# A change to a kernel

A Trainium2 kernel in raw Bass. Each change is traced through the code before it is run; then its result is given, and at the end why.

## The inputs

The reference program's inputs, by name, type and shape:

~~~text
x: float32 [4, 64, 256, 256]
L0_conv_z: float32 [1, 256, 33]
L0_conv_Xw1: float32 [33, 64]
L0_conv_Xb1: float32 [64]
L0_conv_Xw2: float32 [64, 64]
L0_conv_Xb2: float32 [64]
L0_conv_Xw3: float32 [64, 64]
L0_conv_Xb3: float32 [64]
L0_conv_Xwo: float32 [64, 64]
L0_conv_Xfreq: float32 [1, 64]
L0_conv_Yw1: float32 [33, 64]
L0_conv_Yb1: float32 [64]
L0_conv_Yw2: float32 [64, 64]
L0_conv_Yb2: float32 [64]
L0_conv_Yw3: float32 [64, 64]
L0_conv_Yb3: float32 [64]
L0_conv_Ywo: float32 [64, 64]
L0_conv_Yfreq: float32 [1, 64]
L0_conv_bias: float32 [64]
~~~

## The kernel

This version passes the check below.

~~~python
import math
from contextlib import ExitStack
import concourse.bass as bass
from concourse import mybir
F32 = mybir.dt.float32
F32R = mybir.dt.float32r
I32 = mybir.dt.int32
ALU = mybir.AluOpType
ACT = mybir.ActivationFunctionType
AX_X = mybir.AxisListType.X
P = 128
B, C, S = 4, 64, 256
EMB, ORDER = 33, 64
HB = S // P
IMG = HB * S
STRIDE = 9
GROUPS = -(-S // STRIDE)
N_SAMPLES = -(-(B * S * S) // STRIDE)
EPS = 0.01
N_ITER = 5
GLEN = S + P
MAGIC = 1.5 * 2.0 ** 23
TWO_PI = 2 * math.pi
PI_HI = 6.28125
PI_MID = math.floor((TWO_PI - PI_HI) * 2.0 ** 21) / 2.0 ** 21
PI_LO = TWO_PI - PI_HI - PI_MID
PI_BELOW = 3.1415925
MIN_DEC = -math.log(0.01) / 1.5
MAX_DEC = -math.log(0.01) / 0.3
SWEEPS = 2
PER = B // SWEEPS
UNITS = SWEEPS * C
LAST = UNITS - 1
BLOCKS = PER * HB
XW = BLOCKS * S
GW = GROUPS * STRIDE
ZROWS = BLOCKS * GROUPS // 2
ZW = 2 * C + 1
X_SLOTS, T_SLOTS, H_SLOTS = 5, 3, 3
ROWS = P // 2
TROWS = 2
TW = TROWS * XW
SWEEP_TILES = ROWS // TROWS
TILES = SWEEPS * SWEEP_TILES
KEPT = 14
PIECES = 2
O_SLOTS = 4
MASK_COLS = 288
def conv_whiten(nc, x, first, hidden, columns, bias, out):
    g_dram = nc.dram_tensor("filters", [2 * C, GLEN], F32, kind="Internal").ap()
    y_dram = nc.dram_tensor("convolved", [SWEEPS * P, ROWS * XW], F32, kind="Internal").ap()
    with ExitStack() as ctx:
        def sb(name, shape, dt=F32):
            return ctx.enter_context(nc.sbuf_tensor(name, shape, dt))
        def sem(name):
            return ctx.enter_context(nc.semaphore(name))
        kept = sb("kept", [P, KEPT * TW])
        rounded = sb("rounded", [P, 14 * 2 * S], F32R)
        def rounded_at(k, n):
            return rounded[:, k * 2 * S:(k + 1) * 2 * S].rearrange("p (f n) -> p f n", n=n)
        t_hi = [rounded_at(k, S) for k in range(T_SLOTS)]
        t_lo = [rounded_at(3 + k, S) for k in range(T_SLOTS)]
        x_hi = [rounded_at(6 + k, S) for k in range(2)]
        x_lo = [rounded_at(8 + k, S) for k in range(2)]
        v_hi = [rounded_at(10 + k, S) for k in range(2)]
        v_lo = [rounded_at(12 + k, S) for k in range(2)]
        plain = sb("plain", [P, T_SLOTS * 2 * P + 2 * 2 * S + H_SLOTS * 2 * S])
        t_f32 = [plain[:, k * 2 * P:(k + 1) * 2 * P].rearrange("p (f n) -> p f n", n=P) for k in range(T_SLOTS)]
        at = T_SLOTS * 2 * P
        v_f32 = [plain[:, at + k * 2 * S:at + (k + 1) * 2 * S].rearrange("p (f n) -> p f n", n=S) for k in range(2)]
        at += 2 * 2 * S
        hankel = [plain[:, at + k * 2 * S:at + (k + 1) * 2 * S].rearrange("p (f n) -> p f n", n=S)
                  for k in range(H_SLOTS)]
        x_all = sb("x_all", [P, X_SLOTS * XW])
        x_sb = [x_all[:, k * XW:(k + 1) * XW] for k in range(X_SLOTS)]
        y_all = sb("y_all", [P, 2 * XW])
        y_sb = [y_all[:, k * XW:(k + 1) * XW] for k in range(2)]
        masked_all = sb("masked_all", [P, 2 * BLOCKS * GW])
        masked = [masked_all[:, k * BLOCKS * GW:(k + 1) * BLOCKS * GW].rearrange("p (i w) -> p i w", w=GW)
                  for k in range(2)]
        z_all = sb("z_all", [P, ZROWS * ZW])
        z_sb = z_all[:, :].rearrange("p (r m) -> p r m", m=ZW)
        mask = sb("mask", [P, MASK_COLS])
        bias_sb = sb("bias_sb", [P, C])
        ident = sb("ident", [P, P])
        sums, sums_first = sb("sums", [P, C + 1]), sb("sums_first", [P, C + 1])
        small = sb("small", [P, 8])
        col = sb("col", [P, 4])
        chan_i, chan, rate = sb("chan_i", [P, 1], I32), sb("chan", [P, 1]), sb("rate", [P, 1])
        arg, turns, hid, pos_f, pos, decay = (kept[:, k * S:(k + 1) * S] for k in range(6))
        pos_i = pos_f.bitcast(I32)
        filt = kept[:, 6 * S:6 * S + GLEN]
        first_sb = kept[0:EMB, 8 * S:8 * S + 2 * ORDER + S]
        w_sb = kept[:, 10 * S:10 * S + 3 * P].rearrange("p (l n) -> p l n", l=3)
        index, idx, near = (kept[:, 12 * S + k * MASK_COLS:12 * S + (k + 1) * MASK_COLS] for k in range(3))
        o_cols = (O_SLOTS - 1) * TW
        cov, sq, tm, dmat, ym0, ym1, zm0, zm1 = (z_all[:, o_cols + k * P:o_cols + (k + 1) * P] for k in range(8))
        ym, zm = (ym0, ym1), (zm0, zm1)
        ident15, ident_eps, halves, twice = (x_sb[X_SLOTS - 1][:, k * P:(k + 1) * P] for k in range(4))
        t_in = [kept[:, k * TW:(k + 1) * TW] for k in range(KEPT)]
        t_in += [rounded[:, k * TW:(k + 1) * TW].bitcast(F32) for k in range(3)] + [plain[:, 0:TW]]
        after_v = len(t_in)
        t_in += [x_all[:, k * TW:(k + 1) * TW] for k in range(2)]
        after_y = len(t_in)
        t_in += [y_all[:, 0:TW]]
        slots = len(t_in)
        t_out = [z_all[:, k * TW:(k + 1) * TW] for k in range(O_SLOTS - 1)] + [masked_all[:, 0:TW]]
        ps = ctx.enter_context(nc.psum_tensor("ps", [P, 8, S * 2], F32))
        ps_v = [ps[:, 2 * k:2 * k + 2, :] for k in range(2)]
        ps_y = [ps[:, 4 + 2 * k:6 + 2 * k, :] for k in range(2)]
        params_loaded, bias_loaded, w_zeroed = sem("params_loaded"), sem("bias_loaded"), sem("w_zeroed")
        pool_step, ident_ready = sem("pool_step"), sem("ident_ready")
        index_ready, mask_ready = sem("index_ready"), sem("mask_ready")
        pos_ready, f_mm, f_dve, f_sin = sem("pos_ready"), sem("f_mm"), sem("f_dve"), sem("f_sin")
        filt_zeroed, rate_ready = sem("filt_zeroed"), sem("rate_ready")
        decay_ready, filt_ready, filt_stored = sem("decay_ready"), sem("filt_ready"), sem("filt_stored")
        x_loaded = [sem(f"x_loaded{k}") for k in range(X_SLOTS)]
        hankel_loaded = [sem(f"hankel_loaded{k}") for k in range(H_SLOTS)]
        flipped, t_lo_done = sem("flipped"), sem("t_lo_done")
        x_hi_done, x_lo_done = sem("x_hi_done"), sem("x_lo_done")
        v_mm, v_hi_done, v_lo_done = sem("v_mm"), sem("v_hi_done"), sem("v_lo_done")
        y_mm, y_half_mm, y_done, y_half_done = sem("y_mm"), sem("y_half_mm"), sem("y_done"), sem("y_half_done")
        masked_done, z_done, z_last_done = sem("masked_done"), sem("z_done"), sem("z_last_done")
        y_stored = [sem(f"y_stored{k}") for k in range(2)]
        kept_loaded = sem("kept_loaded")
        cov_mm, cov_out = sem("cov_mm"), sem("cov_out")
        n_mm, n_dve, n_act = sem("n_mm"), sem("n_dve"), sem("n_act")
        sums_ready, d_ready = sem("sums_ready"), sem("d_ready")
        t_loaded = [sem(f"t_loaded{k}") for k in range(slots)]
        t_mm = [sem(f"t_mm{u}") for u in range(2)]
        t_act, t_dve = sem("t_act"), sem("t_dve")
        t_stored = [sem(f"t_stored{k}") for k in range(O_SLOTS)]
        def wait(eng, s, value):
            if value > 0:
                eng.wait_ge(s, value)
        def bank(t, u):
            return (t % 2) * 4 + 2 * u
        def row_block(slot, h):
            return x_sb[slot].rearrange("p (b h w) -> p b h w", b=PER, h=HB)[:, :, h, :]
        def z_of(c):
            return z_sb[:, :, 0:2 * C].rearrange("p r (j c) -> p r j c", j=2)[:, :, :, c]
        def grouped(k, lo, hi):
            return masked[k][:, lo:hi, :].rearrange("p i w -> p (i w)").rearrange("p (r j u) -> p r j u", j=2, u=STRIDE)
        def by_image(flat):
            return flat.rearrange("p (b h w) -> p b h w", h=HB, w=S)
        def mask_of(sweep, b, n):
            return bass.AP(tensor=mask, offset=7 * (PER * sweep + b), ap=[[MASK_COLS, P], [7, n], [8, HB], [1, S]])
        def masked_of(k, b, n):
            return masked[k].rearrange("p (b h) w -> p b h w", h=HB)[:, b:b + n, :, 0:S]
        half = [slice(b * IMG, (b + 1) * IMG) for b in range(PER)]
        last_y, last_x = LAST % 2, LAST % X_SLOTS
        block = ctx.enter_context(nc.Block())
        @block.sync
        def _(sp):
            sp.dma_start(first_sb, first).then_inc(params_loaded, 16)
            sp.dma_start(col[:], columns).then_inc(params_loaded, 16)
            sp.wait_ge(w_zeroed, 1)
            for k in range(2):
                h = slice(k * ORDER, (k + 1) * ORDER)
                sp.dma_start(w_sb[h, :, h], hidden[h, :].rearrange("p (l n) -> p l n", l=3)
                             ).then_inc(params_loaded, 16)
            def load_x(q):
                if q >= UNITS:
                    return
                wait(sp, y_done, q - X_SLOTS + 1)
                sp.dma_start(x_sb[q % X_SLOTS], x[q]).then_inc(x_loaded[q % X_SLOTS], 16)
            def load_hankel(q):
                if q >= UNITS:
                    return
                k = q % H_SLOTS
                wait(sp, flipped, q - H_SLOTS + 1)
                wait(sp, t_lo_done, q - H_SLOTS + 1)
                src = bass.AP(tensor=g_dram.tensor, offset=(q % C) * GLEN, ap=[[1, P], [C * GLEN, 2], [1, S]])
                sp.dma_start(hankel[k], src).then_inc(hankel_loaded[k], 16)
            def store_y(q):
                if q < 0:
                    return
                k = q % 2
                wait(sp, y_done, q + 1)
                for h in range(2):
                    dst = bass.AP(tensor=y_dram.tensor, offset=((q // C) * P + h * C + q % C) * ROWS * XW,
                                  ap=[[XW, ROWS], [1, XW]])
                    sp.dma_start(dst, y_sb[k][h * ROWS:(h + 1) * ROWS, :]).then_inc(y_stored[k], 16)
            def tile_in(t, lo, hi):
                sweep, rows = t // SWEEP_TILES, t % SWEEP_TILES
                return bass.AP(tensor=y_dram.tensor, offset=sweep * P * ROWS * XW + rows * TW + lo,
                               ap=[[ROWS * XW, P], [1, hi - lo]])
            def load_kept(q):
                n = (q - (C + 4)) // 2
                if q % 2 or not 0 <= n < KEPT * PIECES:
                    return
                w = TW // PIECES
                lo = n % PIECES * w
                for k in range(2):
                    sp.wait_ge(y_stored[k], 32 * (C // 2))
                sp.dma_start(kept[:, n * w:(n + 1) * w], tile_in(n // PIECES, lo, lo + w)).then_inc(kept_loaded, 16)
            for q in range(4):
                load_x(q)
            sp.dma_start(bias_sb[:], bias.to_broadcast([P, C])).then_inc(bias_loaded, 16)
            sp.wait_ge(filt_ready, 1)
            sp.dma_start(g_dram, filt).then_inc(filt_stored, 16)
            sp.wait_ge(filt_stored, 16)
            for q in range(5):
                load_hankel(q)
            for q in range(UNITS):
                load_x(q + 4)
                store_y(q - 1)
                load_hankel(q + 5)
                load_kept(q)
            def load_tile(t):
                sp.dma_start(t_in[t % slots], tile_in(t, 0, TW)).then_inc(t_loaded[t % slots], 16)
            def store_tile(t):
                sp.dma_start(out[t], t_out[t % O_SLOTS]).then_inc(t_stored[t % O_SLOTS], 16)
            sp.wait_ge(y_mm, UNITS)
            for t in range(KEPT, after_v):
                load_tile(t)
            store_y(LAST)
            for t in range(after_v, after_y):
                load_tile(t)
            for k in range(2):
                sp.wait_ge(y_stored[k], 32 * (UNITS // 2))
            sp.wait_ge(masked_done, LAST)
            sp.wait_ge(z_last_done, PER)
            for t in range(after_y, slots):
                load_tile(t)
            for t in range(TILES):
                if t + slots < TILES:
                    sp.wait_ge(t_mm[1], t + 1)
                    load_tile(t + slots)
                sp.wait_ge(t_act, t + 1)
                sp.wait_ge(t_dve, t + 1)
                store_tile(t)
            for k in range(O_SLOTS):
                sp.wait_ge(t_stored[k], 16 * (TILES // O_SLOTS))
        @block.gpsimd
        def _(pool):
            n_step = [0]
            def chained(ins):
                n_step[0] += 1
                ins.then_inc(pool_step, 1)
                pool.wait_ge(pool_step, n_step[0])
            def split_x(q):
                if q >= UNITS:
                    return
                k = q % 2
                wait(pool, x_hi_done, q + 1)
                nc.gpsimd.tensor_tensor(x_lo[k], row_block(q % X_SLOTS, 0), x_hi[k].bitcast(F32),
                                        ALU.subtract).then_inc(x_lo_done, 1)
            nc.gpsimd.memset(w_sb, 0.0).then_inc(w_zeroed, 1)
            nc.gpsimd.iota(pos_i, pattern=[[-1, S]], base=S - 1, channel_multiplier=0)
            chained(nc.gpsimd.iota(chan_i[:], pattern=[[0, 1]], base=0, channel_multiplier=1))
            nc.gpsimd.tensor_copy(pos, pos_i)
            nc.gpsimd.tensor_copy(chan[:], chan_i[:]).then_inc(pos_ready, 1)
            nc.gpsimd.memset(filt, 0.0).then_inc(filt_zeroed, 1)
            nc.gpsimd.memset(small[:], 0.0).then_inc(filt_zeroed, 1)
            nc.gpsimd.iota(index.bitcast(I32), pattern=[[1, MASK_COLS]], base=0,
                           channel_multiplier=S % STRIDE).then_inc(index_ready, 1)
            split_x(0)
            for k in range(2):
                nc.gpsimd.memset(masked[k][:, :, S:], 0.0)
            chained(nc.gpsimd.memset(ident[:], 0.0))
            chained(nc.gpsimd.affine_select(out=ident[:], in_=ident[:], compare_op=ALU.not_equal, fill=1.0,
                                            base=0, pattern=[[-1, P]], channel_multiplier=1))
            chained(nc.gpsimd.memset(z_sb[:, :, 2 * C:], 1.0))
            split_x(1)
            def mask_y(q):
                if q < 0:
                    return
                k = q % 2
                wait(pool, y_done, q + 1)
                wait(pool, z_done, q - 1)
                nc.gpsimd.tensor_tensor(masked_of(k, 0, PER), by_image(y_sb[k]), mask_of(q // C, 0, PER),
                                        ALU.mult).then_inc(masked_done, 1)
            for q in range(UNITS):
                split_x(q + 2)
                mask_y(q - 1)
            nc.gpsimd.tensor_scalar(ident15, ident[:], 1.5, None, ALU.mult)
            chained(nc.gpsimd.tensor_scalar(ident_eps, ident[:], EPS, None, ALU.mult))
            for k in range(2):
                nc.gpsimd.tensor_tensor(twice[:, k * C:(k + 1) * C], ident[:, 0:C], ident[:, C:P], ALU.add)
            nc.gpsimd.memset(halves, 0.5).then_inc(ident_ready, 1)
        @block.scalar
        def _(act):
            def flip(q):
                if q >= UNITS:
                    return
                k, h = q % T_SLOTS, q % H_SLOTS
                act.wait_ge(hankel_loaded[h], 16 * (q // H_SLOTS + 1))
                wait(act, y_mm, q - T_SLOTS + 1)
                nc.scalar.copy(t_f32[k], hankel[h][:, :, :P - 1:-1])
                nc.scalar.copy(t_hi[k], hankel[h][:, :, ::-1]).then_inc(flipped, 1)
            def round_x(q):
                if q >= UNITS:
                    return
                k = q % X_SLOTS
                act.wait_ge(x_loaded[k], 16 * (q // X_SLOTS + 1))
                wait(act, v_mm, q - 1)
                nc.scalar.copy(x_hi[q % 2], row_block(k, 0)).then_inc(x_hi_done, 1)
            def round_v(q):
                k = q % 2
                wait(act, v_mm, q + 1)
                wait(act, y_mm, q - 1)
                nc.scalar.copy(v_f32[k], ps_v[k][:, :, S:2 * S])
                nc.scalar.copy(v_hi[k], ps_v[k][:, :, 0:S]).then_inc(v_hi_done, 1)
            act.wait_ge(rate_ready, 1)
            nc.scalar.activation(decay, pos, ACT.Exp, scale=rate[:]).then_inc(decay_ready, 1)
            round_x(0)
            for layer in range(3):
                act.wait_ge(f_dve, layer + 1)
                nc.scalar.activation(hid, arg, ACT.Sin).then_inc(f_sin, 1)
            round_x(1)
            flip(0)
            flip(1)
            for q in range(UNITS):
                round_v(q)
                round_x(q + 2)
                flip(q + 2)
            act.wait_ge(filt_zeroed, 2)
            nc.scalar.activation(small[:, 7:8], small[:, 7:8], ACT.Sqrt)
            act.wait_ge(n_mm, 1)
            nc.scalar.activation(small[:, 1:2], ps[:, 0, 0:1], ACT.Sqrt).then_inc(n_act, 1)
            act.wait_ge(n_act, 1)
            nc.scalar.activation(small[:, 3:4], small[:, 1:2], ACT.Sqrt).then_inc(n_act, 1)
            act.wait_ge(d_ready, 1)
            for t in range(TILES):
                act.wait_ge(t_mm[0], t + 1)
                wait(act, t_stored[t % O_SLOTS], 16 * (t // O_SLOTS))
                src = ps[:, bank(t, 0):bank(t, 0) + 2, :].rearrange("p r n -> p (r n)")
                nc.scalar.activation(t_out[t % O_SLOTS][:, 0:TW // 2], src, ACT.Identity,
                                     bias=small[:, 6:7]).then_inc(t_act, 1)
        @block.vector
        def _(dve):
            step_sem = ctx.enter_context(nc.semaphore("dve_step"))
            n_step = [0]
            def chained(ins):
                n_step[0] += 1
                ins.then_inc(step_sem, 1)
                dve.wait_ge(step_sem, n_step[0])
            dve.wait_ge(pos_ready, 1)
            step = (MAX_DEC - MIN_DEC) / (C - 1)
            chained(nc.vector.tensor_scalar(rate[0:C, :], chan[0:C, :], -step, -MIN_DEC, ALU.mult, ALU.add))
            chained(nc.vector.tensor_scalar(rate[C:P, :], chan[C:P, :], -step, C * step - MIN_DEC, ALU.mult, ALU.add))
            nc.vector.tensor_scalar(rate[:], rate[:], 1.0 / (S - 1), None, ALU.mult).then_inc(rate_ready, 1)
            dve.wait_ge(params_loaded, 16 * 4)
            for layer in range(3):
                dve.wait_ge(f_mm, layer + 1)
                chained(nc.vector.tensor_scalar(arg, ps[:, 0, 0:S], col[:, layer:layer + 1], col[:, 3:4],
                                                ALU.add, ALU.mult))
                chained(nc.vector.tensor_scalar(turns, arg, 1.0 / TWO_PI, MAGIC, ALU.mult, ALU.add))
                chained(nc.vector.tensor_scalar(turns, turns, MAGIC, None, ALU.subtract))
                for part in (PI_HI, PI_MID, PI_LO):
                    chained(nc.vector.scalar_tensor_tensor(arg, turns, -part, arg, ALU.mult, ALU.add))
                nc.vector.tensor_scalar(arg, arg, PI_BELOW, -PI_BELOW, ALU.min, ALU.max).then_inc(f_dve, 1)
                if layer == 0:
                    dve.wait_ge(index_ready, 1)
                    chained(nc.vector.tensor_copy(idx, index.bitcast(I32)))
                    chained(nc.vector.tensor_scalar(near, idx, 1.0 / STRIDE, MAGIC, ALU.mult, ALU.add))
                    chained(nc.vector.tensor_scalar(near, near, MAGIC, float(STRIDE), ALU.subtract, ALU.mult))
                    chained(nc.vector.tensor_tensor(idx, idx, near, ALU.subtract))
                    nc.vector.tensor_scalar(mask[:], idx, 0.0, None, ALU.is_equal).then_inc(mask_ready, 1)
                dve.wait_ge(f_sin, layer + 1)
            dve.wait_ge(decay_ready, 1)
            chained(nc.vector.tensor_scalar(decay[0:C, :], decay[0:C, :], 1.0 / (2 * S), None, ALU.mult))
            dve.wait_ge(filt_zeroed, 1)
            dve.wait_ge(f_mm, 4)
            nc.vector.tensor_tensor(filt[:, 0:S], ps[:, 0, 0:S], decay, ALU.mult).then_inc(filt_ready, 1)
            def split_v(q):
                k = q % 2
                dve.wait_ge(v_hi_done, q + 1)
                nc.vector.tensor_tensor(v_lo[k], ps_v[k][:, :, 0:S], v_hi[k].bitcast(F32),
                                        ALU.subtract).then_inc(v_lo_done, 1)
            def split_t(q):
                if q >= UNITS:
                    return
                k, h = q % T_SLOTS, q % H_SLOTS
                wait(dve, flipped, q + 1)
                nc.vector.tensor_tensor(t_lo[k], hankel[h][:, :, ::-1], t_hi[k].bitcast(F32),
                                        ALU.subtract).then_inc(t_lo_done, 1)
            def finish_y(q):
                if q < 0:
                    return
                k = q % 2
                wait(dve, y_stored[k], 32 * (q // 2))
                wait(dve, masked_done, q - 1)
                wait(dve, y_mm, q + 1)
                nc.vector.scalar_tensor_tensor(y_sb[k], x_sb[q % X_SLOTS], bias_sb[:, q % C:q % C + 1],
                                               ps_y[k].rearrange("p a n -> p (a n)"),
                                               ALU.mult, ALU.add).then_inc(y_done, 1)
            def sum_masked(q):
                if q < 0:
                    return
                wait(dve, masked_done, q + 1)
                nc.vector.tensor_reduce(z_of(q % C), grouped(q % 2, 0, BLOCKS), AX_X, ALU.add).then_inc(z_done, 1)
            def take_sums(to, bank_of_cov):
                for k in range(2):
                    h = slice(k * C, (k + 1) * C)
                    nc.vector.tensor_copy(to[h, 0:C], ps[h, bank_of_cov, h])
                return nc.vector.tensor_copy(to[:, C:C + 1], ps[:, bank_of_cov, 2 * C:ZW])
            split_t(0)
            split_t(1)
            dve.wait_ge(bias_loaded, 16)
            for q in range(UNITS):
                split_v(q)
                finish_y(q - 1)
                split_t(q + 2)
                if q == C + 2:
                    dve.wait_ge(cov_mm, 1)
                    take_sums(sums_first, 2).then_inc(cov_out, 1)
                sum_masked(q - 2)
            def finish_half(b):
                nc.vector.scalar_tensor_tensor(y_sb[last_y][:, half[b]], x_sb[last_x][:, half[b]],
                                               bias_sb[:, C - 1:C], ps_y[last_y][:, b, :], ALU.mult, ALU.add
                                               ).then_inc(y_half_done, 1)
                dve.wait_ge(y_half_done, b + 1)
                return nc.vector.tensor_tensor(masked_of(last_y, b, 1), by_image(y_sb[last_y])[:, b:b + 1],
                                               mask_of(SWEEPS - 1, b, 1), ALU.mult)
            dve.wait_ge(y_stored[last_y], 32 * (LAST // 2))
            dve.wait_ge(masked_done, LAST - 1)
            dve.wait_ge(y_half_mm, 1)
            chained(finish_half(0))
            dve.wait_ge(y_mm, UNITS)
            finish_half(1).then_inc(y_done, 1)
            sum_masked(LAST - 1)
            dve.wait_ge(y_done, UNITS)
            for b in range(PER):
                w = ZROWS // PER
                nc.vector.tensor_reduce(z_of(C - 1)[:, b * w:(b + 1) * w, :], grouped(last_y, b * HB, (b + 1) * HB),
                                        AX_X, ALU.add).then_inc(z_last_done, 1)
            dve.wait_ge(cov_mm, 2)
            chained(take_sums(sums, 0))
            nc.vector.tensor_tensor(sums[:], sums[:], sums_first[:], ALU.add).then_inc(sums_ready, 1)
            chained(nc.vector.memset(cov, 0.0))
            dve.wait_ge(ident_ready, 1)
            dve.wait_ge(cov_mm, 3)
            for k in range(2):
                h = slice(k * C, (k + 1) * C)
                chained(nc.vector.scalar_tensor_tensor(cov[h, h], ps[h, 1, 0:C], 1.0 / N_SAMPLES,
                                                       ident_eps[h, h], ALU.mult, ALU.add))
            nc.vector.tensor_scalar(small[:, 5:6], ps[:, 1, C:C + 1], 1.0 / N_SAMPLES, None, ALU.mult)
            chained(nc.vector.tensor_tensor(sq, cov, cov, ALU.mult))
            nc.vector.tensor_reduce(small[:, 0:1], sq, AX_X, ALU.add).then_inc(n_dve, 1)
            dve.wait_ge(n_act, 1)
            chained(nc.vector.reciprocal(small[:, 2:3], small[:, 1:2]))
            nc.vector.tensor_scalar(ym[0], cov, small[:, 2:3], None, ALU.mult).then_inc(n_dve, 1)
            dve.wait_ge(n_act, 2)
            chained(nc.vector.reciprocal(small[:, 4:5], small[:, 3:4]))
            n = 1
            for it in range(N_ITER):
                if it == 0:
                    nc.vector.scalar_tensor_tensor(tm, ym[0], -0.5, ident15, ALU.mult, ALU.add
                                                   ).then_inc(n_dve, 1)
                else:
                    n += 1
                    dve.wait_ge(n_mm, n)
                    nc.vector.scalar_tensor_tensor(tm, ps[:, 1, 0:P], -0.5, ident15, ALU.mult, ALU.add
                                                   ).then_inc(n_dve, 1)
                a = (it + 1) % 2
                if it < N_ITER - 1:
                    n += 1
                    dve.wait_ge(n_mm, n)
                    nc.vector.tensor_copy(ym[a], ps[:, 2, 0:P])
                    nc.vector.tensor_copy(zm[a], ps[:, 3, 0:P]).then_inc(n_dve, 1)
                else:
                    n += 1
                    dve.wait_ge(n_mm, n)
                    nc.vector.tensor_scalar(dmat, ps[:, 3, 0:P], small[:, 4:5], None, ALU.mult).then_inc(n_dve, 1)
            dve.wait_ge(n_mm, n + 1)
            nc.vector.tensor_scalar(small[:, 6:7], ps[:, 1, 0:1], -1.0, None, ALU.mult).then_inc(d_ready, 1)
            dve.wait_ge(d_ready, 1)
            for t in range(TILES):
                dve.wait_ge(t_mm[1], t + 1)
                wait(dve, t_stored[t % O_SLOTS], 16 * (t // O_SLOTS))
                src = ps[:, bank(t, 1):bank(t, 1) + 2, :].rearrange("p r n -> p (r n)")
                nc.vector.tensor_scalar(t_out[t % O_SLOTS][:, TW // 2:TW], src, small[:, 6:7], None, ALU.add
                                        ).then_inc(t_dve, 1)
        @block.tensor
        def _(pe):
            mm = nc.tensor.matmul
            pe.wait_ge(params_loaded, 16 * 4)
            mm(ps[:, 0, 0:S], first_sb[:, 0:2 * ORDER], first_sb[:, 2 * ORDER:], start=True, stop=True
               ).then_inc(f_mm, 1)
            for layer in range(3):
                pe.wait_ge(f_sin, layer + 1)
                mm(ps[:, 0, 0:S], w_sb[:, layer, :], hid, start=True, stop=True).then_inc(f_mm, 1)
            pe.wait_ge(filt_ready, 1)
            def toeplitz(o, hi, lo, block1, k, f, b):
                for m in range(HB):
                    cols = slice(m * P, (m + 1) * P)
                    wide = o[:, b, m * S:(m + 1) * S]
                    mm(wide, hi[:, b, cols], t_hi[k][:, f, :], start=True, stop=False)
                    mm(wide, hi[:, b, cols], t_lo[k][:, f, :], start=False, stop=False)
                    mm(wide, lo[:, b, cols], t_hi[k][:, f, :], start=False, stop=False)
                    last = mm(o[:, b, m * S + P:(m + 1) * S], block1[:, b, cols], t_f32[k][:, f, :],
                              start=False, stop=True)
                return last
            def make_v(q):
                if q >= UNITS:
                    return
                pe.wait_ge(x_lo_done, q + 1)
                pe.wait_ge(t_lo_done, q + 1)
                wait(pe, v_lo_done, q - 1)
                for b in range(PER):
                    last = toeplitz(ps_v[q % 2], x_hi[q % 2], x_lo[q % 2], row_block(q % X_SLOTS, 1),
                                    q % T_SLOTS, 0, b)
                last.then_inc(v_mm, 1)
            def make_y(q):
                pe.wait_ge(v_lo_done, q + 1)
                wait(pe, y_done, q - 1)
                for b in range(PER):
                    last = toeplitz(ps_y[q % 2], v_hi[q % 2], v_lo[q % 2], v_f32[q % 2], q % T_SLOTS, 1, b)
                    if q == LAST and b == 0:
                        last.then_inc(y_half_mm, 1)
                last.then_inc(y_mm, 1)
            def covariance(bank_of_cov, rows):
                for r in rows:
                    last = mm(ps[:, bank_of_cov, 0:ZW], z_sb[:, r, 0:2 * C], z_sb[:, r, :],
                              start=(r == 0), stop=(r == ZROWS - 1))
                return last
            make_v(0)
            for q in range(UNITS):
                if q == C + 2:
                    pe.wait_ge(z_done, C)
                    covariance(2, range(ZROWS)).then_inc(cov_mm, 1)
                    make_y(q)
                    pe.wait_ge(cov_out, 1)
                    make_v(q + 1)
                    continue
                make_v(q + 1)
                make_y(q)
            pe.wait_ge(z_done, LAST)
            for b in range(PER):
                w = ZROWS // PER
                pe.wait_ge(z_last_done, b + 1)
                last = covariance(0, range(b * w, (b + 1) * w))
            last.then_inc(cov_mm, 1)
            pe.wait_ge(ident_ready, 1)
            pe.wait_ge(sums_ready, 1)
            mm(ps[:, 1, 0:C + 1], twice, sums[:], start=True, stop=True).then_inc(cov_mm, 1)
            pe.wait_ge(n_dve, 1)
            mm(ps[:, 0, 0:1], halves, small[:, 0:1], start=True, stop=True).then_inc(n_mm, 1)
            n = 2
            for it in range(N_ITER):
                a = it % 2
                zz = ident[:] if it == 0 else zm[a]
                if it > 0:
                    n += 1
                    pe.wait_ge(n_dve, n)
                    mm(ps[:, 1, 0:P], zz, ym[a], start=True, stop=True).then_inc(n_mm, 1)
                n += 1
                pe.wait_ge(n_dve, n)
                if it < N_ITER - 1:
                    mm(ps[:, 2, 0:P], ym[a], tm, start=True, stop=True)
                mm(ps[:, 3, 0:P], tm, zz, start=True, stop=True).then_inc(n_mm, 1)
            pe.wait_ge(n_dve, n + 1)
            mm(ps[:, 1, 0:1], dmat, small[:, 5:6], start=True, stop=True).then_inc(n_mm, 1)
            pe.wait_ge(d_ready, 1)
            for t in range(TILES):
                if t < KEPT:
                    pe.wait_ge(kept_loaded, 16 * KEPT * PIECES)
                k = t % slots
                wait(pe, t_loaded[k], 16 * (t // slots + (1 if k >= KEPT else 0)))
                for u in range(2):
                    wait(pe, t_dve if u else t_act, t - 1)
                    for r in range(2):
                        w = (2 * u + r) * IMG
                        last = mm(ps[:, bank(t, u) + r, :], dmat, t_in[k][:, w:w + IMG], start=True, stop=True)
                    last.then_inc(t_mm[u], 1)
def kernel(**inputs):
    import numpy as np
    import concourse.bacc as bacc
    from concourse.bass_utils import run_bass_kernel_spmd
    a = {k: np.asarray(v) for k, v in inputs.items()}
    x = a["x"].reshape(SWEEPS, PER, C, HB, P, S).transpose(0, 2, 4, 1, 3, 5).reshape(UNITS, P, XW)
    def both(name):
        return np.concatenate([a[f"L0_conv_{n}{name}"].reshape(ORDER, -1) for n in "XY"], axis=0)
    arrays = {
        "x": x,
        "first": np.concatenate([a["L0_conv_Xw1"], a["L0_conv_Yw1"], a["L0_conv_z"][0, ::-1, :].T], axis=1),
        "hidden": np.concatenate([both("w2"), both("w3"), both("wo")], axis=1),
        "columns": np.concatenate([both("b1"), both("b2"), both("b3"), both("freq")], axis=1),
        "bias": a["L0_conv_bias"].reshape(1, C),
    }
    arrays = {k: np.ascontiguousarray(v) for k, v in arrays.items()}
    nc = bacc.Bacc("TRN2", target_bir_lowering=False, num_devices=1, dynamic_dma_scratch_size=1024)
    aps = [nc.dram_tensor(k, v.shape, mybir.dt.from_np(v.dtype), kind="ExternalInput").ap()
           for k, v in arrays.items()]
    out = nc.dram_tensor("out", [TILES, P, TW], F32, kind="ExternalOutput").ap()
    conv_whiten(nc, *aps, out)
    r = run_bass_kernel_spmd(nc, [arrays], core_ids=[0])
    tiles = r.results[0]["out"].reshape(SWEEPS, SWEEP_TILES, 2, C, TROWS, PER, HB, S)
    return np.ascontiguousarray(tiles.transpose(0, 5, 3, 6, 2, 1, 4, 7)).reshape(B, C, S, S)
~~~

## The check

Each version is built for the chip and then run in the instruction-level simulator with its race detector on. The run must end, and the outputs must be finite and agree with the reference within bounds. A version can fail by a data race, a semaphore race, a deadlock, NaN or inf, wrong values, a read of memory that it has not written, or a refusal by the build. The simulator fills memory that was never written with NaN and refuses most reads of bytes that still belong to an earlier tile.

## Change 1, to the kernel above

~~~diff
--- before.py
+++ after.py
@@ -83,7 +83,7 @@
         mask = sb("mask", [P, MASK_COLS])
         bias_sb = sb("bias_sb", [P, C])
         ident = sb("ident", [P, P])
-        sums, sums_first = sb("sums", [P, C + 1]), sb("sums_first", [P, C + 1])
+        sums, sums_first = sb("sums", [P, C + 1]), sb("sums_first", [P, ZW])
         small = sb("small", [P, 8])
         col = sb("col", [P, 4])
         chan_i, chan, rate = sb("chan_i", [P, 1], I32), sb("chan", [P, 1]), sb("rate", [P, 1])
@@ -94,8 +94,8 @@
         w_sb = kept[:, 10 * S:10 * S + 3 * P].rearrange("p (l n) -> p l n", l=3)
         index, idx, near = (kept[:, 12 * S + k * MASK_COLS:12 * S + (k + 1) * MASK_COLS] for k in range(3))
         o_cols = (O_SLOTS - 1) * TW
-        cov, sq, tm, dmat, ym0, ym1, zm0, zm1 = (z_all[:, o_cols + k * P:o_cols + (k + 1) * P] for k in range(8))
-        ym, zm = (ym0, ym1), (zm0, zm1)
+        cov, sq, t_even, t_odd, dmat, wm, mm_sq, zm = (z_all[:, o_cols + k * P:o_cols + (k + 1) * P] for k in range(8))
+        tm = (t_even, t_odd)
         ident15, ident_eps, halves, twice = (x_sb[X_SLOTS - 1][:, k * P:(k + 1) * P] for k in range(4))
         t_in = [kept[:, k * TW:(k + 1) * TW] for k in range(KEPT)]
         t_in += [rounded[:, k * TW:(k + 1) * TW].bitcast(F32) for k in range(3)] + [plain[:, 0:TW]]
@@ -124,8 +124,11 @@
         y_stored = [sem(f"y_stored{k}") for k in range(2)]
         kept_loaded = sem("kept_loaded")
         cov_mm, cov_out = sem("cov_mm"), sem("cov_out")
-        n_mm, n_dve, n_act = sem("n_mm"), sem("n_dve"), sem("n_act")
-        sums_ready, d_ready = sem("sums_ready"), sem("d_ready")
+        masked_half, sums_ready, sums_upper = sem("masked_half"), sem("sums_ready"), sem("sums_upper")
+        sq_ready, norm_mm, n_act = sem("sq_ready"), sem("norm_mm"), sem("n_act")
+        t_ready, sq_mm, sq_copied = sem("t_ready"), sem("sq_mm"), sem("sq_copied")
+        w_mm, w_copied, z_mm, z_copied = sem("w_mm"), sem("w_copied"), sem("z_mm"), sem("z_copied")
+        d_made, mean_mm, d_ready = sem("d_made"), sem("mean_mm"), sem("d_ready")
         t_loaded = [sem(f"t_loaded{k}") for k in range(slots)]
         t_mm = [sem(f"t_mm{u}") for u in range(2)]
         t_act, t_dve = sem("t_act"), sem("t_dve")
@@ -219,8 +222,8 @@
                 load_tile(t)
             for k in range(2):
                 sp.wait_ge(y_stored[k], 32 * (UNITS // 2))
-            sp.wait_ge(masked_done, LAST)
-            sp.wait_ge(z_last_done, PER)
+            sp.wait_ge(masked_half, PER)
+            sp.wait_ge(z_last_done, 2 * PER)
             for t in range(after_y, slots):
                 load_tile(t)
             for t in range(TILES):
@@ -269,6 +272,11 @@
                 k = q % 2
                 wait(pool, y_done, q + 1)
                 wait(pool, z_done, q - 1)
+                if q == LAST - 1:
+                    for b in range(PER):
+                        nc.gpsimd.tensor_tensor(masked_of(k, b, 1), by_image(y_sb[k])[:, b:b + 1],
+                                                mask_of(SWEEPS - 1, b, 1), ALU.mult).then_inc(masked_half, 1)
+                    return
                 nc.gpsimd.tensor_tensor(masked_of(k, 0, PER), by_image(y_sb[k]), mask_of(q // C, 0, PER),
                                         ALU.mult).then_inc(masked_done, 1)
             for q in range(UNITS):
@@ -317,7 +325,9 @@
                 flip(q + 2)
             act.wait_ge(filt_zeroed, 2)
             nc.scalar.activation(small[:, 7:8], small[:, 7:8], ACT.Sqrt)
-            act.wait_ge(n_mm, 1)
+            act.wait_ge(cov_mm, 2)
+            nc.scalar.copy(sums[C:P, 0:C], ps[C:P, 0, C:P]).then_inc(sums_upper, 1)
+            act.wait_ge(norm_mm, 1)
             nc.scalar.activation(small[:, 1:2], ps[:, 0, 0:1], ACT.Sqrt).then_inc(n_act, 1)
             act.wait_ge(n_act, 1)
             nc.scalar.activation(small[:, 3:4], small[:, 1:2], ACT.Sqrt).then_inc(n_act, 1)
@@ -391,11 +401,6 @@
                     return
                 wait(dve, masked_done, q + 1)
                 nc.vector.tensor_reduce(z_of(q % C), grouped(q % 2, 0, BLOCKS), AX_X, ALU.add).then_inc(z_done, 1)
-            def take_sums(to, bank_of_cov):
-                for k in range(2):
-                    h = slice(k * C, (k + 1) * C)
-                    nc.vector.tensor_copy(to[h, 0:C], ps[h, bank_of_cov, h])
-                return nc.vector.tensor_copy(to[:, C:C + 1], ps[:, bank_of_cov, 2 * C:ZW])
             split_t(0)
             split_t(1)
             dve.wait_ge(bias_loaded, 16)
@@ -405,30 +410,40 @@
                 split_t(q + 2)
                 if q == C + 2:
                     dve.wait_ge(cov_mm, 1)
-                    take_sums(sums_first, 2).then_inc(cov_out, 1)
-                sum_masked(q - 2)
+                    nc.vector.tensor_copy(sums_first[:], ps[:, 2, 0:ZW]).then_inc(cov_out, 1)
+                if q < LAST:
+                    sum_masked(q - 2)
             def finish_half(b):
                 nc.vector.scalar_tensor_tensor(y_sb[last_y][:, half[b]], x_sb[last_x][:, half[b]],
                                                bias_sb[:, C - 1:C], ps_y[last_y][:, b, :], ALU.mult, ALU.add
                                                ).then_inc(y_half_done, 1)
+            def mask_half(b):
                 dve.wait_ge(y_half_done, b + 1)
                 return nc.vector.tensor_tensor(masked_of(last_y, b, 1), by_image(y_sb[last_y])[:, b:b + 1],
                                                mask_of(SWEEPS - 1, b, 1), ALU.mult)
+            def sum_half(q, b):
+                w = ZROWS // PER
+                nc.vector.tensor_reduce(z_of(q % C)[:, b * w:(b + 1) * w, :], grouped(q % 2, b * HB, (b + 1) * HB),
+                                        AX_X, ALU.add).then_inc(z_last_done, 1)
             dve.wait_ge(y_stored[last_y], 32 * (LAST // 2))
-            dve.wait_ge(masked_done, LAST - 1)
             dve.wait_ge(y_half_mm, 1)
-            chained(finish_half(0))
+            finish_half(0)
+            sum_masked(LAST - 2)
+            dve.wait_ge(z_done, LAST - 1)
+            chained(mask_half(0))
+            dve.wait_ge(masked_half, 1)
+            sum_half(LAST - 1, 0)
+            sum_half(LAST, 0)
             dve.wait_ge(y_mm, UNITS)
-            finish_half(1).then_inc(y_done, 1)
-            sum_masked(LAST - 1)
+            finish_half(1)
+            mask_half(1).then_inc(y_done, 1)
+            dve.wait_ge(masked_half, 2)
+            sum_half(LAST - 1, 1)
             dve.wait_ge(y_done, UNITS)
-            for b in range(PER):
-                w = ZROWS // PER
-                nc.vector.tensor_reduce(z_of(C - 1)[:, b * w:(b + 1) * w, :], grouped(last_y, b * HB, (b + 1) * HB),
-                                        AX_X, ALU.add).then_inc(z_last_done, 1)
+            sum_half(LAST, 1)
             dve.wait_ge(cov_mm, 2)
-            chained(take_sums(sums, 0))
-            nc.vector.tensor_tensor(sums[:], sums[:], sums_first[:], ALU.add).then_inc(sums_ready, 1)
+            nc.vector.tensor_copy(sums[0:C, 0:C], ps[0:C, 0, 0:C])
+            nc.vector.tensor_copy(sums[:, C:C + 1], ps[:, 0, 2 * C:ZW]).then_inc(sums_ready, 1)
             chained(nc.vector.memset(cov, 0.0))
             dve.wait_ge(ident_ready, 1)
             dve.wait_ge(cov_mm, 3)
@@ -436,36 +451,30 @@
                 h = slice(k * C, (k + 1) * C)
                 chained(nc.vector.scalar_tensor_tensor(cov[h, h], ps[h, 1, 0:C], 1.0 / N_SAMPLES,
                                                        ident_eps[h, h], ALU.mult, ALU.add))
+            chained(nc.vector.tensor_tensor(sq, cov, cov, ALU.mult))
+            nc.vector.tensor_reduce(small[:, 0:1], sq, AX_X, ALU.add).then_inc(sq_ready, 1)
             nc.vector.tensor_scalar(small[:, 5:6], ps[:, 1, C:C + 1], 1.0 / N_SAMPLES, None, ALU.mult)
-            chained(nc.vector.tensor_tensor(sq, cov, cov, ALU.mult))
-            nc.vector.tensor_reduce(small[:, 0:1], sq, AX_X, ALU.add).then_inc(n_dve, 1)
             dve.wait_ge(n_act, 1)
             chained(nc.vector.reciprocal(small[:, 2:3], small[:, 1:2]))
-            nc.vector.tensor_scalar(ym[0], cov, small[:, 2:3], None, ALU.mult).then_inc(n_dve, 1)
+            chained(nc.vector.tensor_scalar(wm, cov, small[:, 2:3], None, ALU.mult))
+            nc.vector.scalar_tensor_tensor(tm[0], wm, -0.5, ident15, ALU.mult, ALU.add).then_inc(t_ready, 1)
             dve.wait_ge(n_act, 2)
-            chained(nc.vector.reciprocal(small[:, 4:5], small[:, 3:4]))
-            n = 1
-            for it in range(N_ITER):
-                if it == 0:
-                    nc.vector.scalar_tensor_tensor(tm, ym[0], -0.5, ident15, ALU.mult, ALU.add
-                                                   ).then_inc(n_dve, 1)
-                else:
-                    n += 1
-                    dve.wait_ge(n_mm, n)
-                    nc.vector.scalar_tensor_tensor(tm, ps[:, 1, 0:P], -0.5, ident15, ALU.mult, ALU.add
-                                                   ).then_inc(n_dve, 1)
-                a = (it + 1) % 2
-                if it < N_ITER - 1:
-                    n += 1
-                    dve.wait_ge(n_mm, n)
-                    nc.vector.tensor_copy(ym[a], ps[:, 2, 0:P])
-                    nc.vector.tensor_copy(zm[a], ps[:, 3, 0:P]).then_inc(n_dve, 1)
-                else:
-                    n += 1
-                    dve.wait_ge(n_mm, n)
-                    nc.vector.tensor_scalar(dmat, ps[:, 3, 0:P], small[:, 4:5], None, ALU.mult).then_inc(n_dve, 1)
-            dve.wait_ge(n_mm, n + 1)
-            nc.vector.tensor_scalar(small[:, 6:7], ps[:, 1, 0:1], -1.0, None, ALU.mult).then_inc(d_ready, 1)
+            nc.vector.reciprocal(small[:, 4:5], small[:, 3:4])
+            for it in range(N_ITER - 1):
+                dve.wait_ge(sq_mm, it + 1)
+                nc.vector.tensor_copy(mm_sq, ps[:, 1, 0:P]).then_inc(sq_copied, 1)
+                if it > 0:
+                    dve.wait_ge(z_mm, it)
+                    nc.vector.tensor_copy(zm, ps[:, 3, 0:P]).then_inc(z_copied, 1)
+                dve.wait_ge(w_mm, it + 1)
+                nc.vector.scalar_tensor_tensor(tm[(it + 1) % 2], ps[:, 2, 0:P], -0.5, ident15, ALU.mult, ALU.add
+                                               ).then_inc(t_ready, 1)
+                if it < N_ITER - 2:
+                    nc.vector.tensor_copy(wm, ps[:, 2, 0:P]).then_inc(w_copied, 1)
+            dve.wait_ge(z_mm, N_ITER - 1)
+            nc.vector.tensor_scalar(dmat, ps[:, 3, 0:P], small[:, 4:5], None, ALU.mult).then_inc(d_made, 1)
+            dve.wait_ge(mean_mm, 1)
+            nc.vector.tensor_scalar(small[:, 6:7], ps[:, 4, 0:1], -1.0, None, ALU.mult).then_inc(d_ready, 1)
             dve.wait_ge(d_ready, 1)
             for t in range(TILES):
                 dve.wait_ge(t_mm[1], t + 1)
@@ -511,54 +520,57 @@
                     if q == LAST and b == 0:
                         last.then_inc(y_half_mm, 1)
                 last.then_inc(y_mm, 1)
-            def covariance(bank_of_cov, rows):
+            def covariance(bank_of_cov, rows, first):
                 for r in rows:
                     last = mm(ps[:, bank_of_cov, 0:ZW], z_sb[:, r, 0:2 * C], z_sb[:, r, :],
-                              start=(r == 0), stop=(r == ZROWS - 1))
+                              start=(r == first), stop=(r == ZROWS - 1))
                 return last
             make_v(0)
             for q in range(UNITS):
                 if q == C + 2:
                     pe.wait_ge(z_done, C)
-                    covariance(2, range(ZROWS)).then_inc(cov_mm, 1)
+                    covariance(2, range(ZROWS), 0).then_inc(cov_mm, 1)
                     make_y(q)
                     pe.wait_ge(cov_out, 1)
                     make_v(q + 1)
                     continue
                 make_v(q + 1)
                 make_y(q)
-            pe.wait_ge(z_done, LAST)
+            pe.wait_ge(v_lo_done, LAST)
+            mm(ps[:, 0, 0:ZW], ident[:], sums_first[:], start=True, stop=False)
+            pe.wait_ge(z_done, LAST - 1)
             for b in range(PER):
                 w = ZROWS // PER
-                pe.wait_ge(z_last_done, b + 1)
-                last = covariance(0, range(b * w, (b + 1) * w))
+                pe.wait_ge(z_last_done, 2 * (b + 1))
+                last = covariance(0, range(b * w, (b + 1) * w), -1)
             last.then_inc(cov_mm, 1)
             pe.wait_ge(ident_ready, 1)
             pe.wait_ge(sums_ready, 1)
+            pe.wait_ge(sums_upper, 1)
             mm(ps[:, 1, 0:C + 1], twice, sums[:], start=True, stop=True).then_inc(cov_mm, 1)
-            pe.wait_ge(n_dve, 1)
-            mm(ps[:, 0, 0:1], halves, small[:, 0:1], start=True, stop=True).then_inc(n_mm, 1)
-            n = 2
-            for it in range(N_ITER):
-                a = it % 2
-                zz = ident[:] if it == 0 else zm[a]
+            pe.wait_ge(sq_ready, 1)
+            mm(ps[:, 0, 0:1], halves, small[:, 0:1], start=True, stop=True).then_inc(norm_mm, 1)
+            for it in range(N_ITER - 1):
+                pe.wait_ge(t_ready, it + 1)
+                mm(ps[:, 1, 0:P], tm[it % 2], tm[it % 2], start=True, stop=True).then_inc(sq_mm, 1)
                 if it > 0:
-                    n += 1
-                    pe.wait_ge(n_dve, n)
-                    mm(ps[:, 1, 0:P], zz, ym[a], start=True, stop=True).then_inc(n_mm, 1)
-                n += 1
-                pe.wait_ge(n_dve, n)
-                if it < N_ITER - 1:
-                    mm(ps[:, 2, 0:P], ym[a], tm, start=True, stop=True)
-                mm(ps[:, 3, 0:P], tm, zz, start=True, stop=True).then_inc(n_mm, 1)
-            pe.wait_ge(n_dve, n + 1)
-            mm(ps[:, 1, 0:1], dmat, small[:, 5:6], start=True, stop=True).then_inc(n_mm, 1)
-            pe.wait_ge(d_ready, 1)
+                    wait(pe, z_copied, it - 1)
+                    mm(ps[:, 3, 0:P], tm[it % 2], tm[0] if it == 1 else zm, start=True, stop=True).then_inc(z_mm, 1)
+                pe.wait_ge(sq_copied, it + 1)
+                wait(pe, w_copied, it)
+                mm(ps[:, 2, 0:P], mm_sq, wm, start=True, stop=True).then_inc(w_mm, 1)
+            pe.wait_ge(t_ready, N_ITER)
+            pe.wait_ge(z_copied, N_ITER - 2)
+            mm(ps[:, 3, 0:P], tm[(N_ITER - 1) % 2], zm, start=True, stop=True).then_inc(z_mm, 1)
+            pe.wait_ge(d_made, 1)
+            mm(ps[:, 4, 0:1], dmat, small[:, 5:6], start=True, stop=True).then_inc(mean_mm, 1)
             for t in range(TILES):
                 if t < KEPT:
                     pe.wait_ge(kept_loaded, 16 * KEPT * PIECES)
                 k = t % slots
                 wait(pe, t_loaded[k], 16 * (t // slots + (1 if k >= KEPT else 0)))
+                if t == 1:
+                    pe.wait_ge(d_ready, 1)
                 for u in range(2):
                     wait(pe, t_dve if u else t_act, t - 1)
                     for r in range(2):
~~~

### Trace

1. The diff, hunk by hunk.
 - `sums_first` grows from 65 to `ZW` = 129 columns.
 - Six of the eight P-wide slices of `z_all` are renamed; `tm` becomes a pair.
 - `n_mm`, `n_dve` are replaced by specific semaphores; `masked_half`, `sums_upper` are new.
 - SP waits for `masked_half` 2 and `z_last_done` 4 before loading over `y_all`.
 - Pool masks unit 6 in two halves, incrementing `masked_half`.
 - ACT copies `sums[C:P, 0:C]` from bank 0.
 - DVE drops `take_sums`, copies the whole first covariance, skips `sum_masked` at q = 7, and reorders the tail. `dve.wait_ge(masked_done, LAST - 1)` is deleted.
 - DVE's Newton loop is rewritten over banks 1, 2, 3, with the mean in bank 4.
 - PE seeds bank 0 with `ident` times `sums_first`, rewrites the Newton products, and moves its `d_ready` wait to t = 1.

2. Constants: UNITS = 8, LAST = 7, PER = 2, BLOCKS = 4, XW = 1024, TW = 2048, GW = 261, ZROWS = 58, `last_y` = 1. `sums_first` gains 256 bytes per partition, which is small; the full allocation is not close enough to a known limit to need a sum here.

3. Counts of `masked_done`. Pool calls `mask_y(0)` to `mask_y(6)`. Units 0 to 5 increment `masked_done`, six in all; unit 6 increments `masked_half` twice. Does any wait ask for seven? `finish_y(6)` asks for 5, and `sum_masked(5)` asks for 6. SP's old wait for 7 was replaced. No hang.

4. Counts of `z_last_done`, `y_done`, `z_done`. The four `sum_half` calls give 4; PE waits for 2 and then 4, SP for 4. `y_done` gets 7 from `finish_y` and one from `mask_half(1)`, so 8. `z_done` gets five in the loop (units 0 to 4, at q = 2 to 6) and one from `sum_masked(LAST - 2)`, so 6; PE asks for `LAST - 1` = 6. All are met.

5. The masked buffers. `mask_half(0)` writes `masked[1]`, last read by `sum_masked(5)`; `dve.wait_ge(z_done, LAST - 1)` closes that. Pool's unit 6 writes `masked[0]`, last read by `sum_masked(4)`; `wait(pool, z_done, q - 1)` asks for 5. Closed. `grouped(q % 2, 0, 2)` is 2·261/18 = 29 rows, equal to `ZROWS // PER`.

6. The y buffers. `finish_half(0)` writes `y_sb[1][:, 0:512]`. Earlier readers of `y_sb[1]` are unit 5's DMA store, and Pool's `mask_y(5)`, which reads `by_image(y_sb[1])` whole. The store is covered by `dve.wait_ge(y_stored[last_y], 96)`. What covers the Pool read?
 It increments `masked_done` to 6. DVE's waits on that semaphore before the write are: q = 6, `finish_y(5)` asks 4 and `sum_masked(4)` asks 5; q = 7, `finish_y(6)` asks 5, and `sum_masked(5)` is now skipped by `if q < LAST`. The first wait for 6 is inside `sum_masked(LAST - 2)`, one line after `finish_half(0)`. The deleted line asked for exactly 6.

7. Is there an indirect path from `mask_y(5)` to that write? `y_half_mm` comes from `make_y(7)`, which needs `v_lo_done` 8 and `y_done` 6. `v_lo_done` 8 goes back through `v_hi_done` 8 and `v_mm` 8 to `x_lo_done` 8, the increment of `split_x(7)`. Pool issues `split_x(7)` in its trip q = 5, before `mask_y(4)` and before `mask_y(5)` in trip 6, so this gives nothing about `mask_y(5)`. PE's `z_done` 4 and `cov_out` lead to DVE, whose largest Pool wait is 5. SP's stores wait for `y_done` only. ACT never waits on `masked_done`. No path exists: the Pool read of `y_sb[1]` and the DVE write to it are unordered. In time, the matmuls of units 6 and 7 probably let Pool finish, but that is duration, not a wait. Finding: an SBUF write after an unguarded read.

8. Bank 0 after the covariance. ACT waits for `cov_mm` 2 and reads `ps[C:P, 0, C:P]`, partitions 64 to 127. DVE waits for the same 2 and reads `ps[0:C, 0, 0:C]`, other quadrants, then `ps[:, 0, 2 * C:ZW]` over all 128 partitions. The last read and ACT's share bank 0 in quadrants 2 and 3, with no wait between them. The Trainium skill's PSUM page counts reads by two engines on one bank and quadrant as a collision, disjoint columns included. This is a second finding, later in time.

9. The bank 0 seed. PE writes after `v_lo_done` 7, which follows both ACT's and DVE's reads of `ps_v[0]` for unit 6. `sums_first` is written before `cov_out`, which PE awaited; `ident` precedes `split_x(1)` through chained waits. `covariance(0, ..., -1)` never sets start, so it adds to the seeded columns 0 to 128. Correct.

10. The Newton loop. t_ready: 1 from `tm[0]`, then four, total 5 = `N_ITER`. `z_copied`: it = 1, 2, 3 gives 3 = `N_ITER - 2`. `w_copied`: it = 0, 1, 2; PE at it = 3 asks 3. `z_mm`: 3 in the loop and 1 after, and DVE asks 4. With W = ZY and T = 1.5I − W/2, the next W is T²W, as coded, for commuting symmetric matrices; Z becomes TZ. At it = 1 the product uses `tm[0]` as the first Z, and `tm[0]` is overwritten at that trip only after `z_mm` 1. At it = 2, PE's write of bank 3 waits for `z_copied` 1. `mm_sq` is overwritten only after `sq_mm`, behind the previous `w_mm` in PE order. Values hold and no cycle appears.

11. The first tile. Tile 0 writes banks 0 to 3; their last readers precede `d_made`. Tile 1 writes bank 4, read for `small[:, 6:7]`, and `pe.wait_ge(d_ready, 1)` at t = 1 guards it. Both readers of tile 0 wait for `d_ready` first.

12. Weighing. Counts, algebra and shapes hold, so neither a hang nor wrong values is expected. First met is `finish_half(0)` over Pool's read of `y_sb[1]`, absent from every ordering chain whatever the schedule; the bank 0 reads by ACT and DVE come later. The forecast is that the race detector reports a data race.

Verdict before the run: it fails with a data race (chance of passing: 6 in 100).

### Result

The version failed with a data race.

~~~text
RaceCondition: Single-core race (core 0)
WRITE(y_all) without proper synchronization with prior op READ(y_all) which is Pool instruction #272, but this WRITE is only synchronized with Pool instructions through #271.
Prior Instruction I-2104 :  PL TensorTensor wait:S[z_done]>=124 out=[dt.float32@masked_all_set+1044:[[2088, 128], [261, 4], [1, 256]]] in=[dt.float32@y_all_set+1024:[[2048, 128], [1, 1024]], dt.float32@mask_set+14:[[288, 128], [7, 2], [8, 2], [1, 256]]] op=AluOpType.mult  update:S[masked_done]++1
Current Instruction I-5064 : DVE TensorScalarPtr wait:S[y_half_mm]>=1 out=[dt.float32@y_all_set+1024:[[2048, 128], [1, 512]]] in=[dt.float32@x_all_set+2048:[[5120, 128], [1, 512]], dt.float32@bias_sb_set+63:[[64, 128], [1, 1]], dt.float32@ps_set+3072:[[4096, 128], [1, 512]]] op0=AluOpType.mult reverse0=False op1=AluOpType.add reverse1=False apply_transpose=False is_tensor_scalar_addr=False is_scalar_tensor_tensor=True is_tensor_tensor_scan=False negate_second_output=False  update:S[y_half_done]++1
~~~

## Trying a fix

Step 6 found it: Pool I-2104, waiting `z_done` 124, is `mask_y(125)`; DVE I-5064 is `finish_half(0)`, synchronized only through Pool #271, not #272. With `UNITS` 128 the deleted wait asked 126. Restore it; order step 8's bank 0 reads too, by `sums_upper`.

~~~diff
--- before.py
+++ after.py
@@ -427,4 +427,5 @@
                                         AX_X, ALU.add).then_inc(z_last_done, 1)
             dve.wait_ge(y_stored[last_y], 32 * (LAST // 2))
+            dve.wait_ge(masked_done, LAST - 1)
             dve.wait_ge(y_half_mm, 1)
             finish_half(0)
@@ -444,4 +445,5 @@
             dve.wait_ge(cov_mm, 2)
             nc.vector.tensor_copy(sums[0:C, 0:C], ps[0:C, 0, 0:C])
+            dve.wait_ge(sums_upper, 1)
             nc.vector.tensor_copy(sums[:, C:C + 1], ps[:, 0, 2 * C:ZW]).then_inc(sums_ready, 1)
             chained(nc.vector.memset(cov, 0.0))
~~~

Units 0 to 125 give exactly 126 increments of `masked_done`, and `mask_y(125)` needs only earlier DVE work, so the restored wait orders the read before the write without a cycle. ACT raises `sums_upper` after `cov_mm` 2 and needs nothing later from DVE, so that wait ends too. The remaining risk is a fault hidden in the rewritten Newton loop or the seeded bank 0; the recounted semaphores show none. Chance of passing: 88 in 100.

The patched version passed the check.

The run confirms that, with the restored wait for 126, no race is reported and the outputs agree; the patched version was not run on a chip. The patch cures the fault. It gives up the overlap of `finish_half(0)` with Pool's masking of unit 125, but keeps `sum_masked(LAST - 2)` after that write. The `sums_upper` wait, which no run tested alone, puts DVE's column copy after ACT's and makes `pe.wait_ge(sums_upper, 1)` redundant.

## Why change 1 failed

The race message gives the deciding rule: a write must be synchronized with the prior read of the same bytes. Before the change, the deleted wait stood ahead of this write, and so did `sum_masked(LAST - 2)`, which the loop still ran in its last trip and which awaits the same count. A chip is exposed too: the Trainium skill's architecture page says engines run in parallel and order only through semaphores, so unit 125 could be masked from unit 127's values. Whether timing would expose it was not run.

The trace in hindsight. Step 6 decided it, and step 7 shut the indirect paths, but both carry wrong numbers. Step 2 is false in "UNITS = 8, LAST = 7": `C` is 64, so `UNITS` is 128 and `LAST` is 127. Steps 1, 3 to 7 and 9 inherit it. Recounted, `masked_done` gets 126 increments, `z_done` 126 and `y_done` 128. The unguarded Pool read is `mask_y(125)`, DVE's largest earlier wait on `masked_done` is 125, and the `y_stored` wait asks for 2016, not 96. In step 7, `split_x(127)` is issued in trip 125 and `mask_y(125)` in trip 126. The conclusions hold with these numbers.

Step 2's "not close enough to a known limit" is also doubtful. The printed tensors add to 226380 bytes per partition after the change, 2996 below the 229376 of 224 KiB, before the 1024 asked for as DMA scratch. The program reached the simulator, so the space doubt is settled.

Step 8's second finding was not reached by the failing run. In the patched version DVE waits for `sums_upper` before its read of all 128 partitions, so ACT's read of bank 0 comes first. Nothing printed shows whether this checker would have reported those two reads.

To carry over. When a change moves a write to a reused buffer, or drops a wait ahead of it, list every earlier reader of that buffer and check that the write is ordered after each one, by a wait or an explicit drain or by a chain of waits through other engines, with the counts taken from the constants as printed; a deleted or skipped wait may have guarded a different buffer from the one its neighbouring line uses.
